# A change to a kernel

A Trainium2 kernel in raw Bass. Each change is traced through the code before it is run; then its result is given, and at the end why.

## The inputs

From the reference program:

~~~python
kernel_name = 'mk_adaln_d1_jaxref_r4_25defa'
_drawn_inputs = setup_inputs
def setup_inputs(seed: int=0):
    np.random.seed(seed)
    _w = jnp.asarray
    def _L0_attn_setup():
        import jax, jax.numpy as jnp
        import numpy as np
        B, S, D = (2, 512, 256)
        H = 16
        HD = D // H
        WINDOW = 128
        SCALE = HD ** (-0.5)
        def _local_mask(seq_len):
            idx = jnp.arange(seq_len)
            band = jnp.abs(idx[:, None] - idx[None, :]) <= WINDOW // 2
            return jnp.where(band, 0.0, -jnp.inf).astype(jnp.float32)
        key = jax.random.key(seed)
        ks = jax.random.split(key, 5)
        x = jax.random.normal(ks[0], (B, S, D), dtype=jnp.float32)
        w_qkv = jax.random.normal(ks[1], (D, 3 * D), dtype=jnp.float32) * D ** (-0.5)
        b_qkv = jax.random.normal(ks[2], (3 * D,), dtype=jnp.float32) * 0.02
        w_out = jax.random.normal(ks[3], (D, D), dtype=jnp.float32) * D ** (-0.5)
        b_out = jax.random.normal(ks[4], (D,), dtype=jnp.float32) * 0.02
        return {'x': x, 'w_qkv': w_qkv, 'b_qkv': b_qkv, 'w_out': w_out, 'b_out': b_out}
    _L0_attn_in = _L0_attn_setup()
    def _L0_ffn_setup():
        import jax, jax.numpy as jnp
        import numpy as np
        B, S, H, I = (2, 512, 256, 128)
        E, K, G, TG = (64, 8, 8, 4)
        SCALE = 2.5
        CAP = 256
        key = jax.random.key(seed)
        ks = jax.random.split(key, 6)
        hidden_states = jax.random.normal(ks[0], (B, S, H), jnp.float32)
        gate_w = jax.random.normal(ks[1], (E, H), jnp.float32) * 0.02
        gate_bias = jax.random.normal(ks[2], (E,), jnp.float32) * 0.02
        w_gate = jax.random.normal(ks[3], (E, H, I), jnp.float32) * (1.0 / np.sqrt(H))
        w_up = jax.random.normal(ks[4], (E, H, I), jnp.float32) * (1.0 / np.sqrt(H))
        w_down = jax.random.normal(ks[5], (E, I, H), jnp.float32) * (1.0 / np.sqrt(I))
        return {'hidden_states': hidden_states, 'gate_w': gate_w, 'gate_bias': gate_bias, 'w_gate': w_gate, 'w_up': w_up, 'w_down': w_down}
    _L0_ffn_in = _L0_ffn_setup()
    _L0_c = _w((lambda *s: np.random.randn(*s).astype(np.float32) * 0.05)(8, 256))
    _L0_wmod = _w((lambda *s: np.random.randn(*s).astype(np.float32) * 0.05)(256, 6 * 256) * 256 ** (-0.5))
    _d = {'L0_attn_x': _L0_attn_in['x'], 'L0_attn_w_qkv': _L0_attn_in['w_qkv'], 'L0_attn_b_qkv': _L0_attn_in['b_qkv'], 'L0_attn_w_out': _L0_attn_in['w_out'], 'L0_attn_b_out': _L0_attn_in['b_out'], 'L0_ffn_gate_w': _L0_ffn_in['gate_w'], 'L0_ffn_gate_bias': _L0_ffn_in['gate_bias'], 'L0_ffn_w_gate': _L0_ffn_in['w_gate'], 'L0_ffn_w_up': _L0_ffn_in['w_up'], 'L0_ffn_w_down': _L0_ffn_in['w_down'], 'L0_c': _L0_c, 'L0_wmod': _L0_wmod}
    _x0 = _d['L0_attn_x']
    _d['L0_attn_x'] = jax.random.normal(jax.random.fold_in(jax.random.key(seed), 1), (8, 512, 256), dtype=_x0.dtype)
    del _x0
    return _d
def setup_inputs(seed=0):
    import zlib
    import numpy as np
    out = dict(_drawn_inputs(seed))
    spreads = {}
    factors = {'L0_attn_b_qkv': 4.962, 'L0_attn_b_out': 5.555}
    for name, (base, spread) in spreads.items():
        noise = np.random.default_rng([zlib.crc32(name.encode()), seed]).standard_normal(out[name].shape)
        drawn = base * np.exp(spread * noise) if base else spread * noise
        out[name] = jnp.asarray(drawn.astype(out[name].dtype))
    for name, factor in factors.items():
        out[name] = (out[name] * factor).astype(out[name].dtype)
    return out
~~~

## The kernel

This version passes the check below. Parts that the changes do not touch are left out, as marked.

~~~python
from contextlib import ExitStack
import concourse.bass as bass
from concourse import mybir
F32 = mybir.dt.float32
BF16 = mybir.dt.bfloat16
F16 = mybir.dt.float16
I32 = mybir.dt.int32
I16 = mybir.dt.int16
U32 = mybir.dt.uint32
ALU = mybir.AluOpType
ACT = mybir.ActivationFunctionType
AX_X = mybir.AxisListType.X
P = 128
B, S, D = 8, 512, 256
H, HD, BAND = 16, 16, 64
E, K, G, TG = 64, 8, 8, 4
CAP, I = 256, 128
N = B * S
T = S // P
C = D // P
U = T + 1
KW = S + 2 * BAND
QUADS, HQ = H // 4, 4
SLOTS = QUADS * U
EG = E // G
SCALE = float(HD) ** -0.5
EPS = 1e-5
ROUTE_SCALE = 2.5
HW = D + E + 4
IDCOL = D + E
SLOTROWS = E * CAP
BEHIND = float(1 << 19)
NEG = -1e30
TAKEN = -3e38
PAIRS = [(0, 0), (0, 1), (1, 0), (1, 1), (0, 2), (2, 0)]
MROW = len(PAIRS) * HD
KROWS = MROW + 2
NPT = 4
TURN = (0, 2, 1, 3)
PER = dict(
# ... lines 41 to 47 left out
AT = dict(
# ... lines 49 to 53 left out
def at(name, slot):
    return [k for k, s in enumerate(AT[name]) if s == slot]
SEND = {21: 2, 22: 2, 23: 1, 24: 2, 25: 2, 26: 2, 27: 2, 28: 2, 29: 2, 30: 1, 31: 2, 32: 2, 33: 1, 34: 2, 35: 1,
        36: 1, 37: 1, 38: 2, 39: 2}
assert sum(SEND.values()) == T * K
SENT_BEFORE = {slot: sum(n for s, n in SEND.items() if s < slot) for slot in SEND}
ROUTE_PARTS = [0, 3, 7, 11, 14, 17, 20, 23, 27, 31, 32, 36, 38]
class Batch:
    def __init__(self, b, half, par):
        self.b, self.half, self.par = b, half, par
def batch(b):
    return Batch(b, b // 2, b % 2)
def build(nc, x, w_qkv, b_qkv, w_out, b_out, gate_w, gate_bias, w_gate, w_up, w_down, c, wmod, out):
    with ExitStack() as ctx:
        sems = {name: ctx.enter_context(nc.semaphore("s_" + name)) for name in PER}
        def sem(name):
            return ctx.enter_context(nc.semaphore(name))
        def ps(name, n=512):
            return ctx.enter_context(nc.psum_tensor(name, [P, n], F32))
        def dram(name, shape, dt=F32):
            return nc.dram_tensor(name, shape, dt, kind="Internal").ap()
        def hold(eng, s, v):
            if not isinstance(v, int):
                eng.compute_val(v)
                eng.wait_ge(s_const, NCONST)
            eng.wait_ge(s, v)
        def need(eng, s, v):
            if not isinstance(v, int) or v > 0:
                eng.wait_ge(s, v)
        def after(eng, name, bt, k, apart=False):
            v = bt.b * PER[name] + k
            if isinstance(v, int) and v <= 0:
                return
            if apart or eng is nc.sync or eng is nc.gpsimd:
                hold(eng, sems[name], v)
            else:
                eng.wait_ge(sems[name], v)
        def parts_stored(eng, bt, j, k):
            v = bt.b * 32 + 16 * k
            if isinstance(v, int) and v <= 0:
                return
            hold(eng, parts_st[j % 2], v)
        s_par = sem("params_loaded")
        s_cin = sem("c_loaded")
        s_wm1 = sem("wmod_of_first_norm_loaded")
        s_wm2 = sem("rest_of_wmod_loaded")
        s_wq = sem("projection_weights_loaded")
        s_const = sem("constants_made")
        s_pe0 = sem("start_products")
        s_v0 = sem("start_vector_steps")
        s_a0 = sem("start_scalar_steps")
        s_ones = sem("rows_of_ones_loaded")
        s_mod_st = sem("mod_rows_stored")
        s_zero = sem("accumulators_zeroed")
        parts_st = [sem("parts_stored_even"), sem("parts_stored_odd")]
        x_ld = [sem("x_loaded_even"), sem("x_loaded_odd")]
        sent = [sem("rows_sent_even"), sem("rows_sent_odd")]
        s_blank = sem("blank_rows_made")
        s_blank_st = sem("blank_rows_stored")
        s_ix2 = sem("operand_constants")
        s_v1 = sem("gate_steps")
        s_fg = sem("gate_rows_loaded")
        def sbt(stack, name, shape, dt=F32):
            return stack.enter_context(nc.sbuf_tensor(name, shape, dt))
        ident = sbt(ctx, "ident", [P, P])
        ACCROWS = N + CAP
        ZCOLS = ACCROWS * D // B // P // 2
        bS = [ps("scores0"), ps("scores1")]
        bST = [ps("scoresT0"), ps("scoresT1")]
        bO = ps("outT")
        bT = ps("turns")
        bA = ps("stageA")
        bC = ps("stageC")
        parts_d = [dram(f"parts_d{i}", [2, 3, D, S], BF16) for i in range(2)]
        mod_d = dram("mod_d", [B, 5, D])
# ... lines 129 to 135 left out
        before = sb("before", [P, P], BF16)
# ... lines 137 to 171 left out
        MT = sb("MT", [32, P], BF16)
        PT = [sb(f"PT{i}", [P, 2, 2 * P]) for i in range(NPT)]
        OTs = sb("OTs", [P, S])
        rec = sb("rec", [P, T, HQ])
        on = sb("on", [P, T, D])
# ... lines 177 to 213 left out
        NW, NX, NY = 36, 12, 6
        WEIGHTS_BEHIND = 19
# ... lines 216 to 230 left out
        NF = 8
# ... lines 232 to 234 left out
        eng_moe = dict(
            w_ld=[sem(f"weights_loaded{i}") for i in range(NW)],
            x_ld=[sem(f"slots_loaded{i}") for i in range(NX)],
            y_st=[sem(f"rows_added{i}") for i in range(NY)],
            xTp=sem("rows_turned"), xTc=sem("first_features_kept"), xTd=sem("second_features_kept"), gp=sem("gate_up_made"),
            sg=sem("silu_done"),
            hm=sem("hidden_done"), yp=sem("expert_out_made"), yc=sem("expert_out_scaled"),
            f2_ld=sem("third_sums_loaded"),
            f_ld=[sem(f"sums_loaded{i}") for i in range(NF)], fsum=sem("last_sums"),
            f_st=sem("out_stored"),
        )
        mo = eng_moe
        ACC = [e % 3 if e < 54 else e % 2 for e in range(E)]
        NCONST = 27
        NSET = 4
        BLANKS = 32
        BLANK_AT = {0: [0, 0, 1, 1, 2, 2, 3, 4, 5, 14, 15, 16, 17, 18], 1: [0, 1, 2, 3, 4, 5, 6, 7, 8, 13, 14, 15]}
        BLANKS_FIRST = BLANKS - sum(len(v) for v in BLANK_AT.values())
        FILLS = {4: [0, 1], 0: [2, 3], 1: [4, 5], 2: [6, 7], 3: []}
        LATE = dict(onT=(bA, bST[0]), op=(bST[1], bO), h2T=(bA, bST[0]), cnt=bT)
        empty_rows = slots_d.rearrange("(h p q e) c -> h q p (e c)", h=2, p=P, e=4)
        def blank_rows(eng, n):
            h, q = divmod(n, BLANKS // 2)
            eng.dma_start(empty_rows[h, q], blank[:, h].rearrange("p e c -> p (e c)")).then_inc(s_blank_st, 16)
        def rows_added(eng, e):
            eng.wait_ge(mo["y_st"][e % NY], 32 * (e // NY + 1))
        block = ctx.enter_context(nc.Block())
        def ahead_of(now, nxt, g, u):
            q = g + 1 + (u == U - 1)
            return (now, q) if q < QUADS else (nxt, q - QUADS)
        def batches(body):
            for b in range(B):
                body(batch(b - 1) if b > 0 else None, batch(b), batch(b + 1) if b < B - 1 else None)
        @block.sync
        def _(sp):
            bc = lambda ap, n: ap.rearrange("(o d) -> o d", o=1).to_broadcast([P, n])
            sp.dma_start(cin, c[:, :]).then_inc(s_cin, 16)
            sp.dma_start(xt[:], x[0].rearrange("(t p) d -> p t d", p=P)).then_inc(x_ld[0], 16)
            sp.dma_start(wm[:, :, 0:2 * D], wmod.rearrange("(c p) n -> p c n", p=P)[:, :, 0:2 * D]).then_inc(s_wm1, 16)
            sp.dma_start(wqkv[:], w_qkv.rearrange("(c p) n -> p c n", p=P)).then_inc(s_wq, 16)
            sp.dma_start(bqk[:], b_qkv[0:4 * P].rearrange("(c p) -> p c", p=P),
                         allow_slow_non_contiguous=True).then_inc(s_wq, 16)
            sp.dma_start(wm[:, :, 2 * D:6 * D], wmod.rearrange("(c p) n -> p c n", p=P)[:, :, 2 * D:6 * D]
# ... lines 278 to 290 left out
            def zero_acc(bt):
                i = slice(bt.b, bt.b + 1)
                if bt.b == 0:
                    sp.dma_start(acc_d[0][N:ACCROWS, :].rearrange("(p r) d -> p (r d)", p=P), zero[:, 0:CAP * D // P]
                                 ).then_inc(s_zero, 16)
                for k in range(1, 3):
                    for h in range(2):
                        dst = acc_d[k].rearrange("r d -> (r d)").rearrange("(b h p n) -> b h p n", b=B, h=2, p=P)[i, h]
                        sp.dma_start(dst.rearrange("o p n -> p (o n)"), zero[:]).then_inc(s_zero, 16)
            def load_w(e, n):
                sp.dma_start(wgu[n][:, 0], w_gate[e].rearrange("o (c p) i -> p (o c) i", p=P)).then_inc(mo["w_ld"][n], 16)
                sp.dma_start(wgu[n][:, 1], w_up[e].rearrange("o (c p) i -> p (o c) i", p=P)).then_inc(mo["w_ld"][n], 16)
                sp.dma_start(wd[n][:], w_down[e].rearrange("o i d -> i (o d)")).then_inc(mo["w_ld"][n], 16)
            def load_x(bt):
                after(sp, "xn", bt, 0)
                row = x[bass.ds(bt.b, 1)] if not isinstance(bt.b, int) else x[bt.b:bt.b + 1]
                sp.dma_start(xt[:], row.rearrange("o (t p) d -> p (o t) d", p=P)).then_inc(x_ld[bt.par], 16)
            def load_c(bt):
                after(sp, "h2", bt, 0)
                after(sp, "xs", bt, 0)
                i = bass.ds(bt.b, 1) if not isinstance(bt.b, int) else slice(bt.b, bt.b + 1)
                sp.dma_start(xc[:], x[i].rearrange("o (t p) d -> p (o t) d", p=P)).then_inc(sems["c_ld"], 16)
                sp.dma_start(mr[:], mod_d[i, 0:4, :].rearrange("o k d -> o (k d)").to_broadcast([P, 4 * D])
                             ).then_inc(sems["c_ld"], 16)
            def store_parts(bt, j):
                after(sp, "lpart", bt, j + 1)
                after(sp, "mpart", bt, j + 1)
                after(sp, "hpart", bt, j + 1)
                if j == 0:
                    after(sp, "qk_ld", bt, 0)
                    after(sp, "qk_ld1", bt, 0)
                f = TURN[j]
                dst = parts_d[bt.par][f // 2, :, (f % 2) * P:(f % 2 + 1) * P, :]
                sp.dma_start(dst.rearrange("k p s -> p k s"), parts[:, j % 2, :, :]).then_inc(parts_st[j % 2], 16)
            def load_stack(bt, half):
                parts_stored(sp, bt, 0, half + 1)
                parts_stored(sp, bt, 1, half + 1)
                if bt.b >= 2:
                    after(sp, "STp", Batch(bt.b - 1, 0, 0), 0)
                heads = slice(half * H // 2, (half + 1) * H // 2)
                rows = slice(half * P, (half + 1) * P)
                for which, stack, lo in ((0, Qs, 0), (1, Ks, BAND)):
                    for n, pair in enumerate(PAIRS):
                        src = parts_d[bt.par][which, pair[which], rows, :].rearrange("(h d) s -> d h s", d=HD)
                        sp.dma_start(stack[bt.par][n:MROW:len(PAIRS), heads, lo:lo + S], src
                                     ).then_inc(sems[("qk_ld", "qk_ld1")[half]], 16)
            def body(prev, now, nxt):
                for slot in range(SLOTS):
                    g, u = divmod(slot, U)
                    if slot == 0 and nxt:
                        load_x(nxt)
                    if slot == 0 and prev:
                        load_c(prev)
                    for j in at("store", slot) if nxt else []:
# ... lines 345 to 349 left out
                    for _ in at("x1_store", slot) if prev else []:
                        store_x1(prev)
                    if not nxt and slot >= 1:
                        early_w(now, slot)
            def early_w(now, slot):
                if slot == 1:
                    after(sp, "pv", now, 0)
                    after(sp, "vp", Batch(now.b + 1, 0, 0), 0)
                    for j in range(2):
                        parts_stored(sp, Batch(now.b + 1, 0, 0), j, 0)
                after(sp, "exp", now, 2 * slot)
                load_w(slice(slot - 1, slot), slot - 1)
            def store_x1(bt):
                after(sp, "xs", bt, 1)
                sp.dma_start(acc_d[0][bt.b * S:(bt.b + 1) * S, :].rearrange("(t p) d -> p t d", p=P), x1[:]
                             ).then_inc(sems["x1_st"], 16)
# ... lines 366 to 375 left out
            batches(body)
            last = batch(B - 1)
            load_c(last)
            rows = slots_d.rearrange("(h p e) c -> p h e c", h=2, p=P)
            def load_f2():
                rows_added(sp, max(e for e in range(E) if ACC[e] == 2))
                for b in range(B):
                    sp.dma_start(f2[b][:], acc_d[2][b * S:(b + 1) * S, :].rearrange("(p t) d -> p t d", p=P)
                                 ).then_inc(mo["f2_ld"], 16)
            def load_slots(e):
                if e >= NX:
                    rows_added(sp, e - NX)
                sp.dma_start(xg[e % NX][:], rows[:, :, e, :]).then_inc(mo["x_ld"][e % NX], 16)
            after(sp, "pv", batch(B), 0)
            for n in range(WEIGHTS_BEHIND, NW):
                load_w(slice(n, n + 1), n)
            store_x1(last)
            for i in range(2):
                sp.wait_ge(sent[i], 16 * T * K * B // 2)
            for e in range(NX):
                load_slots(e)
            for e in range(E):
                if NX <= e + 8 < E:
                    load_slots(e + 8)
                if e + NW < E:
                    sp.wait_ge(mo["yp"], e + 1)
                    load_w(slice(e + NW, e + NW + 1), e)
                if e == E - 5:
                    load_f2()
            sp.dma_start(fg[:], mod_d[:, 4, :].unsqueeze(0).to_broadcast([P, B, D])).then_inc(s_fg, 16)
            for e in range(E - NY, E):
                rows_added(sp, e)
            def load_f(i, n):
                for k in range(2):
                    sp.dma_start(fa[n][:, k], acc_d[k][0:N, :].rearrange("(b p t) d -> b p t d", b=B, p=P)[i]
                                 .rearrange("o p t d -> p (o t) d")).then_inc(mo["f_ld"][n], 16)
            def store_f(i, n):
                sp.dma_start(out[i].rearrange("o (p t) d -> p (o t) d", p=P), fa[n][:, 0]).then_inc(mo["f_st"], 16)
# ... lines 414 to 425 left out
        def _(pool):
            gp = nc.gpsimd
            n = [0]
            last_slot = pool.to_reg(SLOTROWS - 1)
            last_acc = pool.to_reg(ACCROWS - 1)
            def const(ins):
                ins.then_inc(s_const, 1)
                n[0] += 1
                pool.wait_ge(s_const, n[0])
# ... lines 435 to 441 left out
            def a_rstd(bt):
                after(pool, "aggr", bt, T)
                after(pool, "xn", bt, 0)
                gp.tensor_scalar(ve[:], mv[:, :, 1], EPS, None, ALU.add).then_inc(sems["rstd"], 1)
                after(pool, "rstd", bt, 1)
                gp.tensor_tensor(rs[:], ve[:], half_c[:], ALU.pow).then_inc(sems["rstd"], 1)
                gp.tensor_scalar(nmean[:], mv[:, :, 0], -1.0, None, ALU.mult).then_inc(sems["rstd"], 1)
                after(pool, "rstd", bt, 3)
                gp.tensor_tensor(nmean[:], nmean[:], rs[:], ALU.mult).then_inc(sems["rstd"], 1)
# ... lines 451 to 466 left out
            def c_xb(bt):
                after(pool, "c_ld", bt, 32)
                after(pool, "xb", bt, 0)
                gp.tensor_tensor(gbo[:], mr[:, 0, :], bo[:], ALU.mult).then_inc(sems["xb"], 1)
                after(pool, "xb", bt, 1)
                gp.tensor_tensor(xc[:], xc[:], gbo[:, :].unsqueeze(1).to_broadcast([P, T, D]), ALU.add
                                 ).then_inc(sems["xb"], 1)
            def c_xs(bt):
                after(pool, "xn2", bt, T)
                gp.tensor_tensor(x1[:], x1[:], mr[:, 3, :].unsqueeze(1).to_broadcast([P, T, D]), ALU.mult
                                 ).then_inc(sems["xs"], 1)
            def c_rstd(bt):
                after(pool, "aggr2", bt, T)
                after(pool, "xn2", bt, 0)
                gp.tensor_scalar(ve2[:], mv2[:, :, 1], EPS, None, ALU.add).then_inc(sems["rstd2"], 1)
                after(pool, "rstd2", bt, 1)
                gp.tensor_tensor(rs2[:], ve2[:], half_c[:], ALU.pow).then_inc(sems["rstd2"], 1)
                gp.tensor_scalar(nmean2[:], mv2[:, :, 0], -1.0, None, ALU.mult).then_inc(sems["rstd2"], 1)
                after(pool, "rstd2", bt, 3)
                gp.tensor_tensor(nmean2[:], nmean2[:], rs2[:], ALU.mult).then_inc(sems["rstd2"], 1)
            def send(bt, i):
                if i == 0:
                    pool.wait_ge(s_blank_st, 16 * BLANKS)
                    after(pool, "key", bt, 2)
                    after(pool, "idc", bt, 1)
                    after(pool, "route", bt, PER["route"])
                    after(pool, "h2", bt, 2)
                t, k = divmod(i, K)
                pool.indirect_dma_start(
                    out=slots_d[:, :], in_=H2[bt.par][:, t, :], in_offset=None,
                    out_offset=bass.IndirectOffsetOnAxis(ap=dest[bt.par][:, t, k:k + 1], axis=0),
                    bounds_check=last_slot, oob_is_err=False).then_inc(sent[bt.par], 16)
            def send_some(bt, now, slot, part):
                n = SEND.get(SLOTS + slot, 0)
                mine = range(0, n, 2) if part == 0 else range(1, n, 2)
                if mine:
                    after(pool, "exp", now, 2 * slot + part)
                for i in mine:
                    send(bt, SENT_BEFORE[SLOTS + slot] + (i // 2 if part == 0 else (n + 1) // 2 + i // 2))
            def body(prev, now, nxt):
                for slot in range(SLOTS):
                    g, u = divmod(slot, U)
                    for _ in at("a_rstd", slot) if nxt else []:
                        a_rstd(nxt)
                    for _ in at("xb", slot) if prev else []:
                        c_xb(prev)
                    for _ in at("c_rstd", slot) if prev else []:
                        c_rstd(prev)
                    if now.b >= 2:
                        send_some(batch(now.b - 2), now, slot, 0)
# ... lines 517 to 565 left out
            def scatter(e):
                for h in range(2):
                    pool.indirect_dma_start(
                        out=acc_d[ACC[e]][:, :], in_=ys[e % NY][:, h, :], in_offset=None,
                        out_offset=bass.IndirectOffsetOnAxis(ap=xg[e % NX][:, h, IDCOL:IDCOL + 1].bitcast(U32), axis=0),
                        bounds_check=last_acc, oob_is_err=True, compute_op=ALU.add).then_inc(mo["y_st"][e % NY], 16)
            after(pool, "x1_st", Batch(B, 0, 0), 0)
            pool.wait_ge(s_zero, 16 * (4 * B + 1))
# ... lines 574 to 580 left out
        def _(act):
# ... lines 582 to 584 left out
            def a_norm(bt):
                after(act, "rstd", bt, 4)
                after(act, "hTp", bt, 0)
                for t in range(T):
                    sc_.activation(xn[:, t, :], xt[:, t, :], ACT.Identity, scale=rs[:, t:t + 1], bias=nmean[:, t:t + 1]
                                   ).then_inc(sems["xn"], 1)
            def a_hT(bt, k):
                after(act, "hTp", bt, k + 1)
                after(act, "mcol", bt, 1)
                after(act, "vp", bt, 0)
                sc_.activation(hT[:, k, BAND:BAND + S], bA[:, :], ACT.Identity, scale=mcol[:, 2 + k:3 + k],
                               bias=mcol[:, k:k + 1]).then_inc(sems["hT"], 1)
            def a_p32(bt, j):
                after(act, "proj", bt, j + 1)
                if j >= 2:
                    after(act, "lpart", bt, j - 1)
                else:
                    after(act, "lpart", bt, 0)
                f = TURN[j]
                sc_.activation(p32[j % 2][:], bA[:, :], ACT.Identity, scale=SCALE if f < 2 else 1.0,
                               bias=bqk[:, f:f + 1]).then_inc(sems["p32"], 1)
                after(act, "p32", bt, j + 1)
                parts_stored(act, bt, j, j // 2)
                sc_.activation(parts[:, j % 2, 0, :], p32[j % 2][:], ACT.Copy).then_inc(sems["hpart"], 1)
            def exps(bt, g, u, p):
                m = 10 * g + 2 * u + p
                after(act, "STp", bt, m + 1)
                after(act, "pv", bt, m - NPT + 1)
                w = P if u in (0, U - 1) else 2 * P
                src = bST[m % 2][:, 0:2 * w].rearrange("p (h q) -> p h q", h=2)
                sc_.activation(PT[m % NPT][:, :, 0:w], src, ACT.Exp).then_inc(sems["exp"], 1)
            def take_mT(bt, g):
                after(act, "mTp", bt, g + 1)
                after(act, "mrow_ld", bt, 16 * g)
                sc_.activation(MT[:], bT[0:32, 0:P // 2].bitcast(BF16), ACT.Copy).then_inc(sems["mT"], 1)
                after(act, "mT", bt, g + 1)
                act.dma_start(Qs[bt.par][MROW:KROWS, HQ * g:HQ * g + HQ, :].rearrange("a h q -> a (h q)"),
                              MT[:]).then_inc(sems["mrow_ld"], 16)
            def take_oT(bt, g):
                after(act, "pv", bt, 10 * g + 10)
                after(act, "oTp", bt, g)
                sc_.activation(OTs[:], bO[:, :], ACT.Copy).then_inc(sems["oTs"], 1)
            def c_onT(bt, k, bank=bC):
                after(act, "onTp", bt, k + 1)
                after(act, "op", bt, 0)
                sc_.activation(onT[:, k, :], bank[:, :], ACT.Copy).then_inc(sems["onT"], 1)
            def c_xhat(bt):
                need(act, sent[bt.par], 16 * T * K * (bt.b // 2))
                after(act, "h2Tp", bt, 0)
                after(act, "rstd2", bt, 4)
                for t in range(T):
                    sc_.activation(H2[bt.par][:, t, 0:D], x1[:, t, :], ACT.Identity, scale=rs2[:, t:t + 1],
                                   bias=nmean2[:, t:t + 1]).then_inc(sems["xn2"], 1)
            def c_h2T(bt, k, bank=bC):
                after(act, "h2Tp", bt, k + 1)
                after(act, "lg", bt, 0)
                sc_.activation(h2T[:, k, :], bank[:, :], ACT.Copy).then_inc(sems["h2T"], 1)
            def c_ex(bt):
                after(act, "lg", bt, 1)
                after(act, "route", bt, 0)
                sc_.activation(ex[:], bC[:, 0:T * E], ACT.Exp, scale=-1.0).then_inc(sems["ex"], 1)
            store_blank = lambda n: blank_rows(act, n)
            def body(prev, now, nxt):
                for slot in range(SLOTS):
                    g, u = divmod(slot, U)
                    for i, s in enumerate(BLANK_AT.get(now.b, [])):
# ... lines 651 to 653 left out
                    exps(now, g, u, 1)
                    if u == 3 and (g < QUADS - 1 or nxt):
                        take_mT(*((now, g + 1) if g < QUADS - 1 else (nxt, 0)))
                    if u == 0 and (g > 0 or prev):
                        take_oT(*((now, g - 1) if g > 0 else (prev, QUADS - 1)))
                    for _ in at("a_norm", slot) if nxt else []:
# ... lines 660 to 689 left out
            def take_x(e):
                act.wait_ge(mo["xTp"], 2 * e + 1)
                need(act, mo["gp"], e - 1)
                sc_.activation(xgT[e % 2][:, 0, :], bS[e % 2][:, 0:CAP], ACT.Copy).then_inc(mo["xTc"], 1)
            def silu(e):
                act.wait_ge(mo["gp"], e + 1)
                need(act, mo["hm"], e - 1)
                sc_.activation(sg[e % 2][:], bST[e % 2][:, 0:CAP], ACT.Silu).then_inc(mo["sg"], 1)
            def scale_y(e):
                act.wait_ge(mo["yp"], e + 1)
                if e >= NY:
                    rows_added(act, e - NY)
                yb = bO if e % 2 == 0 else bT
                for h in range(2):
                    sc_.activation(ys[e % NY][:, h, :], yb[:, h * D:(h + 1) * D], ACT.Copy,
                                   scale=xg[e % NX][:, h, D + e:D + e + 1]).then_inc(mo["yc"], 1)
# ... lines 706 to 714 left out
        def _(pe):
# ... lines 716 to 728 left out
            def gate_sums():
                for k in range(C):
                    last = nc.tensor.transpose(bC[:, k * E:(k + 1) * E], gw[:, k * P:(k + 1) * P], ident[0:E, 0:E])
                last.then_inc(s_pe0, 1)
                for n, bank in enumerate((bS[0], bS[1])):
                    for q, col in enumerate(((2, 5), (3, 4))[n]):
                        for k in range(C):
                            last = mm(bank[0:B, q * D:(q + 1) * D], silT[:, k, :], wm[:, k, col * D:(col + 1) * D],
                                      start=(k == 0), stop=(k == C - 1))
                    last.then_inc(s_pe0, 1)
            def a_hT(bt, k):
                after(pe, "xn", bt, T)
                if k == 0:
                    after(pe, "v", bt, 0)
                else:
                    after(pe, "hT", bt, k)
                for t in range(T):
                    last = nc.tensor.transpose(bA[:, t * P:(t + 1) * P], xn[:, t, k * P:(k + 1) * P], ident[:])
                last.then_inc(sems["hTp"], 1)
            def a_proj(bt, j):
                if j == 0:
                    after(pe, "hT", bt, C)
                else:
                    after(pe, "p32", bt, j)
                f = TURN[j]
                for k in range(C):
                    last = mm(bA[:, :], wqkv[:, k, f * P:(f + 1) * P], hT[:, k, BAND:BAND + S], start=(k == 0), stop=(k == C - 1))
                last.then_inc(sems["proj"], 1)
            def a_v(bt, j):
                if j == 0:
                    after(pe, "p32", bt, 4)
                else:
                    after(pe, "v", bt, j)
                for i, u in enumerate(range(2 * j, min(2 * j + 2, U))):
                    for k in range(C):
                        last = mm(bA[:, i * D:(i + 1) * D], hT[:, k, u * P:(u + 1) * P], wqkv[:, k, 2 * D:3 * D],
                                  start=(k == 0), stop=(k == C - 1))
                last.then_inc(sems["vp"], 1)
            def fills(bt, g, ks):
                if not ks:
                    return
                if g == 0 and ks[0] == 0:
                    after(pe, "qk_ld", bt, 192)
                if g == QUADS // 2 and ks[0] == 0:
                    after(pe, "qk_ld1", bt, 192)
                q, kk = Qs[bt.par], Ks[bt.par]
                for n in ks:
                    t, pr = divmod(n, 2)
# ... lines 777 to 782 left out
            def turn_m(bt, g):
                after(pe, "m2", bt, 2 * g + 2)
                after(pe, "on", bt, g - 1)
                nc.tensor.transpose(bT[:, 0:P // 2].bitcast(BF16), M2[:], identb[:]).then_inc(sems["mTp"], 1)
            def qrange(u):
                return max(u - 1, 0) * P, min(u + 1, T) * P
            def scoresT(bt, g, u, p):
                if u == 0 and p == 0:
                    after(pe, "mrow_ld", bt, 16 * (g + 1))
                q, kk = Qs[bt.par], Ks[bt.par]
                lo, hi = qrange(u)
                m = 10 * g + 2 * u + p
                after(pe, "exp", bt, m - 1)
                half = mask[:, 1, P:2 * P] if u == 0 else mask[:, 1, 0:P] if u == U - 1 else mask[:, 1, :]
                mm(bST[m % 2][:, 0:2 * (hi - lo)].rearrange("p (h q) -> p h q", h=2), identb[:],
                   half.unsqueeze(1).to_broadcast([P, 2, hi - lo]), start=True, stop=False, skip_group_check=True)
                for i in range(2):
                    h = HQ * g + 2 * p + i
                    last = mm(bST[m % 2][:, i * (hi - lo):(i + 1) * (hi - lo)], kk[0:KROWS, h, u * P:(u + 1) * P],
                              q[0:KROWS, h, lo:hi], start=False, stop=True, skip_group_check=True)
                last.then_inc(sems["STp"], 1)
            def values(bt, g, u, p):
                if g == 0 and u == 0 and p == 0:
                    after(pe, "v", bt, 3)
                if u == 0 and p == 0:
                    after(pe, "oTs", bt, g)
                lo, hi = qrange(u)
# ... lines 810 to 812 left out
                for i in range(2):
                    j = 2 * p + i
                    last = mm(bO[32 * j:32 * j + 32, lo:hi], Va[bt.par][rows, u, HQ * g + j, :],
                              PT[m % NPT][rows, i, 0:hi - lo], start=(u == 0), stop=(u == U - 1),
                              skip_group_check=True)
                last.then_inc(sems["pv"], 1)
            def turn_o(bt, g):
                after(pe, "oTs", bt, g + 1)
                after(pe, "mT", *((bt, g + 2) if g < QUADS - 1 else (Batch(bt.b + 1, 0, 0), 1)))
                for t in range(T):
                    last = nc.tensor.transpose(bT[:, t * P:(t + 1) * P], OTs[:, t * P:(t + 1) * P], ident[:])
                last.then_inc(sems["oTp"], 1)
            def turn_o_last(bt):
                after(pe, "oTs", bt, QUADS)
                after(pe, "on", bt, QUADS - 1)
                for t in range(T):
                    last = nc.tensor.transpose(bT[:, t * P:(t + 1) * P], OTs[:, t * P:(t + 1) * P], ident[:])
                last.then_inc(sems["oTp"], 1)
            def c_onT(bt, k, bank=bC):
                after(pe, "on", bt, QUADS)
                if bank is bC and k == 0:
                    after(pe, "key", bt, -1)
                elif bank is bC:
                    after(pe, "onT", bt, k)
                for t in range(T):
                    last = nc.tensor.transpose(bank[:, t * P:(t + 1) * P], on[:, t, k * P:(k + 1) * P], ident[:])
                last.then_inc(sems["onTp"], 1)
            def c_op(bt, n, bank=bC):
                after(pe, "onT", bt, C)
                if bank is bC:
                    after(pe, "t1", bt, n)
                for i in range(2):
                    t = 2 * n + i
                    for k in range(C):
                        last = mm(bank[:, i * D:(i + 1) * D], onT[:, k, t * P:(t + 1) * P], wo[:, k, :],
                                  start=(k == 0), stop=(k == C - 1))
                last.then_inc(sems["op"], 1)
            def c_h2T(bt, k, bank=bC):
                after(pe, "h2", bt, 2)
                if bank is bC and k == 0:
                    after(pe, "t1", bt, 2)
                elif bank is bC:
                    after(pe, "h2T", bt, k)
                for t in range(T):
                    last = nc.tensor.transpose(bank[:, t * P:(t + 1) * P], H2[bt.par][:, t, k * P:(k + 1) * P], ident[:])
                last.then_inc(sems["h2Tp"], 1)
            def c_lg(bt):
                after(pe, "h2T", bt, C)
                for t in range(T):
                    for k in range(C):
                        last = mm(bC[:, t * E:(t + 1) * E], h2T[:, k, t * P:(t + 1) * P], gwT[:, k, :],
                                  start=(k == 0), stop=(k == C - 1))
                last.then_inc(sems["lg"], 1)
            def e_cnt(bt, bank=bC):
                after(pe, "ex", bt, 1)
                after(pe, "pre", bt, T + 1)
                mm(bank[:, 0:T * E], before[:], selb[:], start=True, stop=False)
                mm(bank[:, 0:T * E], onesb[0:1, :], enum[:], start=False, stop=False)
                mm(bank[:, 0:T * E], ones64[:], Spre[:, 0:T, :].rearrange("p t e -> p (t e)"), start=False, stop=True
                   ).then_inc(sems["cntp"], 1)
# ... lines 873 to 936 left out
            def turn_x(e):
                par = e % 2
                pe.wait_ge(mo["x_ld"][e % NX], 16 * (e // NX + 1))
                if e == 1:
                    after(pe, "key", batch(B - 1), 2)
                need(pe, mo["xTc"], e - 1)
                need(pe, mo["xTd"], e - 1)
                for k, bank in ((0, bS[par]), (1, bA if par == 0 else bC)):
                    for h in range(2):
                        last = nc.tensor.transpose(bank[:, h * P:(h + 1) * P], xg[e % NX][:, h, k * P:(k + 1) * P],
                                                   ident[:])
                    last.then_inc(mo["xTp"], 1)
            def expert(e):
                par = e % 2
                pe.wait_ge(mo["xTc"], e + 1)
                pe.wait_ge(mo["xTd"], e + 1)
                pe.wait_ge(mo["w_ld"][e % NW], 48 * (e // NW + 1))
                need(pe, mo["hm"], e - 1)
                for a in range(2):
                    for k in range(C):
                        last = mm(bST[par][:, a * CAP:(a + 1) * CAP], wgu[e % NW][:, a, k, :], xgT[par][:, k, :],
                                  start=(k == 0), stop=(k == C - 1))
                last.then_inc(mo["gp"], 1)
            def expert_out(e):
                par = e % 2
                pe.wait_ge(mo["hm"], e + 1)
                need(pe, mo["yc"], 2 * e - 2)
                yb = bO if par == 0 else bT
                for h in range(2):
                    last = mm(yb[:, h * D:(h + 1) * D], hm[par][:, h * P:(h + 1) * P], wd[e % NW][:], start=True, stop=True)
                last.then_inc(mo["yp"], 1)
            turn_x(0)
# ... lines 969 to 976 left out
        def _(dve):
            v = nc.vector
            def a_stats(bt, half):
                ts = range(2 * half, 2 * half + 2)
                if half == 0:
                    dve.wait_ge(x_ld[bt.par], bt.half * 16 + 16)
                for t in ts:
                    v.bn_stats(stats[:, t, :], xt[:, t, :]).then_inc(sems["stats"], 1)
                after(dve, "rstd", bt, 0, apart=True)
                for t in ts:
                    after(dve, "stats", bt, t + 1, apart=True)
                    v.bn_aggr(mv[:, t, :], stats[:, t, :]).then_inc(sems["aggr"], 1)
            def a_mod(bt):
                after(dve, "hT", bt, 0)
                i = bt.b if isinstance(bt.b, int) else None
                src = modT[:, i, :] if i is not None else modT[:, bass.ds(bt.b, 1), :].rearrange("p o n -> p (o n)")
                v.tensor_copy(mcol[:], src).then_inc(sems["mcol"], 1)
            def a_v(bt, j):
                after(dve, "vp", bt, j + 1)
                if not isinstance(bt.b, int) or bt.b >= 2:
                    after(dve, "pv", Batch(bt.b - 1, 0, 0), 0)
                us = slice(2 * j, min(2 * j + 2, U))
                nu = us.stop - us.start
                v.tensor_tensor(Va[bt.par][:, us, :, 0:HD],
                                bA[:, 0:nu * D].rearrange("p (u h d) -> p u h d", u=nu, d=HD),
                                bv[:, :].rearrange("p (h d) -> p h d", d=HD).unsqueeze(1).to_broadcast([P, nu, H, HD]),
                                ALU.add).then_inc(sems["v"], 1)
# ... lines 1004 to 1018 left out
            def split_m(bt, g):
                after(dve, "mTp", bt, g)
                after(dve, "smax", bt, 16 * (g + 1))
                flat = mrowmax[:, :, :].rearrange("p h t -> p (h t)")
                v.tensor_scalar(M2[:, 0:16], flat, -1.0, None, ALU.mult).then_inc(sems["m2"], 1)
                after(dve, "m2", bt, 2 * g + 1)
                v.scalar_tensor_tensor(M2[:, 16:32], flat, -1.0, M2[:, 0:16], ALU.mult, ALU.subtract
                                       ).then_inc(sems["m2"], 1)
            def norm_o(bt, g):
                after(dve, "oTp", bt, g + 1)
                if g == 0:
                    after(dve, "onTp", bt, 0)
                after(dve, "on", bt, g)
                src = bT[:, :].rearrange("p (t h d) -> p t h d", t=T, d=32)
                v.reciprocal(rec[:], src[:, :, :, HD]).then_inc(sems["rec"], 1)
                after(dve, "rec", bt, g + 1)
                v.tensor_tensor(on[:, :, g * 64:(g + 1) * 64].rearrange("p t (h d) -> p t h d", d=HD), src[:, :, :, 0:HD],
                                rec[:, :, :].unsqueeze(3).to_broadcast([P, T, HQ, HD]), ALU.mult).then_inc(sems["on"], 1)
            def c_x1(bt, n, bank=bC):
                after(dve, "op", bt, n + 1)
                after(dve, "x1_st", bt, 0)
                after(dve, "stats2", bt, 0)
                after(dve, "xb", bt, 2)
                dst = x1[:, 2 * n:2 * n + 2, :]
                v.tensor_tensor(dst, bank[:, :].rearrange("p (t d) -> p t d", t=2),
                                mr[:, 0, :].unsqueeze(1).to_broadcast([P, 2, D]), ALU.mult).then_inc(sems["t1"], 1)
                after(dve, "t1", bt, n + 1)
                v.tensor_tensor(dst, dst, xc[:, 2 * n:2 * n + 2, :], ALU.add).then_inc(sems["x1"], 1)
            def c_stats(bt, half):
                ts = range(2 * half, 2 * half + 2)
                after(dve, "x1", bt, half + 1)
                for t in ts:
                    v.bn_stats(stats2[:, t, :], x1[:, t, :]).then_inc(sems["stats2"], 1)
                after(dve, "rstd2", bt, 0, apart=True)
                for t in ts:
                    after(dve, "stats2", bt, t + 1, apart=True)
                    v.bn_aggr(mv2[:, t, :], stats2[:, t, :]).then_inc(sems["aggr2"], 1)
            def c_norm(bt, k):
                rows = H2[bt.par][:, :, 0:D]
                if k == 0:
                    after(dve, "xn2", bt, T)
                else:
                    after(dve, "h2", bt, 1)
                v.tensor_tensor(rows, rows, mr[:, 2 - k, :].unsqueeze(1).to_broadcast([P, T, D]),
                                (ALU.mult, ALU.add)[k]).then_inc(sems["h2"], 1)
            def c_route(bt, part):
                done = [ROUTE_PARTS[part]]
                def step(op, *args, **kw):
                    after(dve, "route", bt, done[0], apart=op in (v.max, v.match_replace))
                    op(*args, **kw).then_inc(sems["route"], 1)
                    done[0] += 1
# ... lines 1070 to 1075 left out
                def pick(t):
                    tt = tmp[:, t * G:(t + 1) * G, :].rearrange("p g e -> p (g e)")
                    rr = rep[:, t * G:(t + 1) * G, :].rearrange("p g e -> p (g e)")
                    step(v.max, top8[:, t, :], tt)
                    step(v.match_replace, rr, top8[:, t, :], tt, TAKEN)
# ... lines 1081 to 1124 left out
                    for t in range(T):
                        after(dve, "pre", bt, t + 1)
                        v.tensor_tensor(Spre[:, t + 1, :], Spre[:, t, :], selb[:, t * E:(t + 1) * E], ALU.add
                                        ).then_inc(sems["pre"], 1)
                elif part == 10:
                    step(v.tensor_tensor, sc[:], sc[:], selb[:], ALU.mult)
                    step(v.tensor_reduce, wsum[:, 0, :], per_t(sc[:, :]), AX_X, ALU.add)
                    step(v.tensor_scalar, wsum[:, 1, :], wsum[:, 0, :], 1e-20, None, ALU.add)
                    step(v.reciprocal, wsum[:, 2, :], wsum[:, 1, :])
                else:
                    step(v.tensor_tensor, per_t(sc[:, :]), per_t(sc[:, :]),
                         wsum[:, 2, :].unsqueeze(2).to_broadcast([P, T, E]), ALU.mult)
                    step(v.tensor_scalar, H2[bt.par][:, :, D:D + E], per_t(sc[:, :]), ROUTE_SCALE, None, ALU.mult)
                    v.tensor_copy(H2[bt.par][:, :, IDCOL].bitcast(I32), token[:, bt.b * T:(bt.b + 1) * T]
                                  ).then_inc(sems["idc"], 1)
                assert done[0] == ROUTE_PARTS[part + 1], (part, done[0])
            def e_key(bt, bank=bC):
                after(dve, "cntp", bt, 1)
                need(dve, sent[bt.par], 16 * T * K * (bt.b // 2))
                v.scalar_tensor_tensor(key[:, :, :].rearrange("p t e -> p (t e)"), selb[:], BEHIND, bank[:, 0:T * E],
                                       ALU.mult, ALU.subtract).then_inc(sems["key"], 1)
                after(dve, "key", bt, 1)
                for t in range(T):
                    v.max(near[:, t, :], key[:, t, :]).then_inc(sems["near"], 1)
                after(dve, "near", bt, T)
                v.tensor_scalar(dest[bt.par][:], near[:], -1.0, BEHIND, ALU.mult, ALU.add).then_inc(sems["key"], 1)
            def body(prev, now, nxt):
                for slot in range(SLOTS):
                    g, u = divmod(slot, U)
                    ahead = ahead_of(now, nxt, g, u)
                    ks = FILLS[u] if ahead[0] else []
                    maxima(*ahead, ks)
                    if u == 2 and ahead[0]:
                        split_m(*ahead)
                    for part in at("route", slot) if prev else []:
                        c_route(prev, part)
                    if slot == 0 and now.b >= 2:
                        e_key(batch(now.b - 2))
                    if u == 1 and (g > 0 or prev):
                        norm_o(*((now, g - 1) if g > 0 else (prev, QUADS - 1)))
                    for half in at("stats", slot) if nxt else []:
# ... lines 1166 to 1177 left out
            def setup(ins):
                ins.then_inc(s_ix2, 1)
                nset[0] += 1
# ... lines 1181 to 1250 left out
            def take_x(e):
                dve.wait_ge(mo["xTp"], 2 * e + 2)
                need(dve, mo["gp"], e - 1)
                bank = bA if e % 2 == 0 else bC
                v.tensor_copy(xgT[e % 2][:, 1, :], bank[:, 0:CAP]).then_inc(mo["xTd"], 1)
            def hidden(e):
                dve.wait_ge(mo["sg"], e + 1)
                need(dve, mo["yp"], e - 1)
                v.tensor_tensor(hm[e % 2][:], bST[e % 2][:, CAP:2 * CAP], sg[e % 2][:], ALU.mult).then_inc(mo["hm"], 1)
            take_x(0)
# ... lines 1261 to 1275 left out
_INS = ["L0_attn_x", "L0_attn_w_qkv", "L0_attn_b_qkv", "L0_attn_w_out", "L0_attn_b_out", "L0_ffn_gate_w",
        "L0_ffn_gate_bias", "L0_ffn_w_gate", "L0_ffn_w_up", "L0_ffn_w_down", "L0_c", "L0_wmod"]
def kernel(**inputs):
    import numpy as np
    import concourse.bacc as bacc
    from concourse.bass_utils import run_bass_kernel_spmd
    nc = bacc.Bacc("TRN2", target_bir_lowering=False, num_devices=1)
    arrays, args = {}, []
    for name in _INS:
        a = np.ascontiguousarray(inputs[name])
        arrays[name + "_dram"] = a
        args.append(nc.dram_tensor(name + "_dram", a.shape, mybir.dt.from_np(a.dtype), kind="ExternalInput").ap())
    out = nc.dram_tensor("out_dram", (B, S, D), F32, kind="ExternalOutput").ap()
# ... lines 1289 to 1292 left out
~~~

## The check

Each version is built for the chip and then run in the instruction-level simulator with its race detector on. The run must end, and the outputs must be finite and agree with the reference within bounds. A version can fail by a data race, a semaphore race, a deadlock, NaN or inf, wrong values, a read of memory that it has not written, or a refusal by the build. The simulator fills memory that was never written with NaN and refuses most reads of bytes that still belong to an earlier tile. The race detector takes semaphore waits and drains, with what follows from them, as order. Queue order serves between TensorE's matmuls and transposes, except in the row-tile case below; on another engine it does not order a compute instruction's write after an earlier compute instruction's read, whatever the distance. It also counts as data races, when nothing orders them, two engines on one PSUM bank and 32-partition quadrant, reads included; two matmuls from different row tiles of one tiling mode into one bank and quadrant; and two Pool instructions in which different Q7 cores both read or both write the same 16 partitions, the cores being counted from each operand's start partition. A wait on an engine's compute instruction covers its earlier compute instructions. Most reads of SBUF or PSUM bytes last written under another tensor's name are refused, padding included.

## Change 1, to the kernel above

~~~diff
--- before.py
+++ after.py
@@ -491,6 +491,8 @@
                     after(pool, "idc", bt, 1)
                     after(pool, "route", bt, PER["route"])
                     after(pool, "h2", bt, 2)
+                if i >= 2 and bt.b < B - 2:
+                    pool.wait_ge(sent[bt.par], 16 * (bt.b // 2 * T * K + i - 1))
                 t, k = divmod(i, K)
                 pool.indirect_dma_start(
                     out=slots_d[:, :], in_=H2[bt.par][:, t, :], in_offset=None,
~~~

### Trace

1. The diff has one hunk, in Pool's `send(bt, i)`. It adds `if i >= 2 and bt.b < B - 2: pool.wait_ge(sent[bt.par], 16 * (bt.b // 2 * T * K + i - 1))` between the `i == 0` block and the indirect DMA. It touches the semaphores `sent[0]` and `sent[1]` as a new waiter. No buffer, PSUM bank, shape or index changes.

2. Which sends meet it? `send_some(batch(now.b - 2), now, slot, 0)` runs under `now.b >= 2`, so the batches sent in `body` are 0 to 5. With B = 8, `bt.b < 6` covers exactly these; batches 6 and 7 stay without the wait. The value is a plain Python int, so no register is involved.

3. Order of i. `SEND` has keys 21 to 39 and SLOTS = 20, so slots 1 to 19 send. For n = 2, part 0 gives SENT_BEFORE + 0 and part 1 gives SENT_BEFORE + 1 + 0; for n = 1 only part 0 sends. T*K = 32 in total, so i runs 0 to 31 in rising order.

4. Can the wait be unreachable? Each send does `.then_inc(sent[bt.par], 16)`.
   - b = 0, i = 2: waits for 16; sends 0 and 1 are issued, up to 32.
   - b = 0, i = 17: waits for 256; 17 issued, up to 272.
   - b = 0, i = 31: waits for 480; 31 issued, up to 496.
   - b = 2, i = 2: waits for 16*(32+1) = 528; 34 issued, up to 544.
   - b = 5, i = 31: waits for 16*(64+30) = 1504; 95 issued on the odd semaphore, up to 1520.
   
   Each value lies below what earlier Pool instructions have already issued, and those DMAs wait on nothing further. Deadlock is closed.

5. Which increments meet the wait? At b = 0, i = 2, sends 0 and 1 have both been issued with no wait between them on `sent[0]`, since `i >= 2` excludes i = 1. The threshold is 16 and the total in flight is 32. The increment of send 0 can meet it, and so can that of send 1, or a mixture of the two.

6. Does something order send 0's completion before send 1's issue? Between them stands `after(pool, "exp", now, 2 * slot + part)`, which follows ScalarE's exponentials and says nothing of DMA completion. Slot 21 has n = 2, so send 1 goes out after the next exp step. That is elapsed time, not an order. The `i == 0` waits concern `s_blank_st`, `key`, `idc`, `route` and `h2`, none of them raised by a send.

7. Does the shared Pool queue supply the order? The Trainium skill's page on DMA bandwidth and descriptors states that a DMA's 16 counts come from engines that finish independently. With two DMAs in flight on one semaphore, a wait for the earlier total can pass on the later one's counts. It also states that one queue does not order the completion of two DMAs. So queue order leaves step 5 open.

8. Later trips. At i = 17 the previous wait (i = 16) demanded 240, while sends 0 to 15 were issued. Send 16 followed, and now 256 is demanded out of 272. The completions of sends 15 and 16 are still alternatives, and even the earlier wait did not prove which 15 had landed. At i = 31 the same holds with 480 of 496. At b = 2 the base of 512 is settled by `need(act, sent[bt.par], 16 * T * K * (bt.b // 2))`, yet 528 of 544 remains ambiguous.

9. The existing waits on `sent` as a contrast: `16 * T * K * (bt.b // 2)` in `c_xhat` and `e_key`, and `16 * T * K * B // 2` on SP, each ask for every send issued so far on that semaphore. The next batch's sends come after `key`, which follows `e_key`'s own wait. Those have one meaning; the new one asks for all but one.

10. Could data go wrong? No buffer is reused on the strength of the new wait: `H2` and `dest` are still guarded by the full-count waits. The DMA's operands are unchanged, so values and unwritten reads give no fault. The wait is a legal sequencer instruction on Pool.

11. Weighing: deadlock, data and legality close. The new wait is a partial threshold on a semaphore with two unordered DMA increments outstanding, first at batch 0, i = 2, and on every schedule by the order the code gives. The residual doubt is that a detector might treat increments from one Pool queue as ordered. The forecast is a semaphore race.

Verdict before the run: it fails with a semaphore race (chance of passing: 12 in 100).

### Result

The version failed with a semaphore race.

~~~text
SemaphoreRace: Pool (I-1165) waits for semaphore $170 rows_sent_even >= 16, which can be met by Pool (I-1155) (incremented it to 16) and also by Pool (I-1157) (incremented it to 32): on hardware the wait may pass after either.
~~~

## Trying a fix

Steps 5 to 7 found this: at batch 0, i = 2, the threshold 16 on rows_sent_even can be met by I-1155 or I-1157, with 32 issued. The term `i - 1` is at fault. A repair must count every issued send; waiting at even i keeps two in flight.

~~~diff
--- before.py
+++ after.py
@@ -492,6 +492,6 @@
                     after(pool, "route", bt, PER["route"])
                     after(pool, "h2", bt, 2)
-                if i >= 2 and bt.b < B - 2:
-                    pool.wait_ge(sent[bt.par], 16 * (bt.b // 2 * T * K + i - 1))
+                if i >= 2 and i % 2 == 0 and bt.b < B - 2:
+                    pool.wait_ge(sent[bt.par], 16 * (bt.b // 2 * T * K + i))
                 t, k = divmod(i, K)
                 pool.indirect_dma_start(
~~~

At even i the wait asks for exactly the sum issued on that semaphore: 32 at batch 0, i = 2, and 544 at batch 2, i = 2. No increment can be missing, and later sends are ordered after the wait. The new risk is a deadlock if a total were unreachable, but i rises without gaps and the counted DMAs are already issued. An ordering fault in left-out lines remains a small doubt. Chance of passing: 93 in 100.

The patched version passed the check.

The run confirms that the full total at even `i` leaves no ambiguous wait and causes no deadlock; the patched version was not run on a chip. This is a cure that keeps the limit of two throttled sends of a batch in flight. It gives up the overlap of send `i` with send `i - 1` at even `i`. "i rises without gaps" rests on `send_some`'s part-1 call, in left-out lines. No other printed place needs mending. The try's sentence that a repair must count every issued send is too strict: a separate semaphore for each send in flight would also let a wait name its send.

## Why change 1 failed

With DMA increments of 16 each, as here, one that a wait did not count is safe only when it is ordered after the wait or after the increments counted. At batch 0, `i = 2`, send 1 is issued before the wait, and no wait for send 0 stands before send 1. The Trainium skill's DMA page states that queue order does not order the completions of two DMAs, so neither condition holds. Before the change, every printed wait on `sent` asked for all sends issued on it.

On a chip the wait could pass with send 0 unfinished, so the throttle would be weaker. No printed line reuses a buffer on its strength, since `c_xhat`, `e_key` and SP keep full-count waits; wrong data is unlikely (not run).

The trace in hindsight. The forecast was right. Steps 5 and 7 decided it and hold: the first gave the two sends that can supply the count, the second the rule. Steps 3 and 6 relied on the part-1 call of `send_some`, which stands in left-out lines. The failing result settles the doubt in step 11: increments from one Pool queue are not taken as ordered. The patched version passed with one semaphore per parity, so sharing it among DMAs was not in itself the fault; asking for less than the issued total, with the uncounted send not ordered after the counted ones, was.

To carry over. When a throttle wait is added on a semaphore shared by several DMAs, compare its threshold with the total of increments that may already be in flight there. A wait for less than all of them names no particular DMA, even when one queue issued them, unless the uncounted DMAs are ordered after the wait or after the increments it counts.
